# A change to a kernel

A Trainium2 kernel in raw Bass. Each change is traced through the code before it is run; then its result is given, and at the end why.

## The inputs

From the reference program:

~~~python
kernel_name = 'mk_gnn_preln_d2_gnn_r8_91cdb6'
~~~

The reference program's inputs, by name, type and shape:

~~~text
x: float32 [6250, 128]
src: int32 [206250]
dst: int32 [206250]
edge_attr_50: float32 [206250, 50]
edge_type_3: int32 [206250]
node_type_3: int32 [6250]
L0_gnn_emb_table: float32 [3, 128]
L0_gnn_W: float32 [3, 128, 128]
L0_gnn_att_src: float32 [3, 128]
L0_gnn_att_dst: float32 [3, 128]
L0_gnn_bias: float32 [3, 128]
L1_gnn_fW1: float32 [50, 128]
L1_gnn_fb1: float32 [128]
L1_gnn_fW2: float32 [128, 128]
L1_gnn_fb2: float32 [128]
L1_gnn_dW: float32 [128, 128]
L1_gnn_db: float32 [128]
L1_gnn_uW1: float32 [128, 128]
L1_gnn_ub1: float32 [128]
L1_gnn_uW2: float32 [128, 128]
L1_gnn_ub2: float32 [128]
~~~

## The kernel

This version passes the check below. Parts that the changes do not touch are left out, as marked.

~~~python
import numpy as np
import concourse.bass as bass
from concourse import mybir
from contextlib import ExitStack
N, D, NT, RBF = 6250, 128, 3, 50
E = 206250
P = 128
CH = 6
UE = CH * P
SL = 6
NU = -(-E // (UE * SL)) * SL
TURNS = NU // SL
# ... lines 13 to 16 left out
W = 32
KEYS = NT * W
G = 7
TILES = -(-N // P)
GROUPS = TILES // G
GN = G * P
NP = TILES * P
NW = NP + W
# ... lines 25 to 32 left out
i32, u16 = mybir.dt.int32, mybir.dt.uint16
ALU, ACT, AX = mybir.AluOpType, mybir.ActivationFunctionType, mybir.AxisListType
def gather(eng, out, table, idx, done):
    eng.indirect_dma_start(out=out, out_offset=None, in_=table[:, :],
                           in_offset=bass.IndirectOffsetOnAxis(ap=idx, axis=0)).then_inc(done, 16)
class Held:
    def __init__(self, nc, ctx):
        sb = lambda name, shape, dt=fp32: ctx.enter_context(nc.sbuf_tensor(name, shape, dt))
        self.cst = sb("cst", [P, 4 * P + KEYS + 1])
        c = self.cst
        self.ident = c[:, 0:P]
# ... lines 44 to 48 left out
        self.rows_w = sb("rows_w", [P, NT, 64])
        self.dst = sb("dst", [P, NU, CH], u16)
        self.key = sb("key", [P, NU, CH], bf16)
        self.ubase = sb("ubase", [P, NU])
        self.base = sb("base", [P, NU])
        self.base_i = sb("base_i", [P, NU], i32)
        self.wide = sb("wide", [P, 1])
# ... lines 56 to 61 stand in the diff
    c[:, P:2 * P] = 1
    c[32, 2 * P:3 * P] = -1
    c[:, 3 * P:4 * P] = SLOPE
    c[:, 4 * P:4 * P + KEYS] = np.arange(KEYS)
    c[:, 4 * P + KEYS] = np.arange(P)
    return c
def node_groups(body):
    def run(eng):
        body(0, 0, True)
        with eng.Fori(0, (GROUPS - 1) // 2) as i:
# ... lines 72 to 86 stand in the diff
        stats, moments = sb("stats", [P, G, 6]), sb("moments", [P, G, 2])
        dev, inv, shift, eps = sb("dev", [P, G]), sb("inv", [P, G]), sb("shift", [P, G]), sb("eps", [P, 1])
        ps_e, ps_x, ps_s, ps_l = pb("ps_e"), pb("ps_x"), pb("ps_s", 512), pb("ps_l", 1024)
        (cst_in, dst_in, typ_in, w_in, att_in, emb_in, nt_in) = (sem(k) for k in "cst_in dst_in typ_in w_in att_in emb_in nt_in".split())
        x_in, out_done, rows_free = ([sem(f"{k}{s}") for s in range(2)] for k in ("x_in", "out_done", "rows_free"))
        (s_lims, s_dst, s_turned, s_cols, s_spread, s_steps, s_weights, s_score, s_const, s_filled, s_onehot, s_emb, s_stats, s_var, s_dev,
         s_inv, s_shift, s_relu, s_feat, s_turn, s_xt, s_scores, s_acc, s_as, s_begun, s_blank) = (sem(k) for k in (
             "lims dst turned cols spread steps weights score const filled onehot emb stats var dev inv shift relu feat turn xt scores acc as begun blank").split())
        block = ctx.enter_context(nc.Block())
        @block.sync
        def _(sp):
            def types(g):
                sp.dma_start(nt_i[:, :], a["node_type_3"][0:1, bass.ds(g * GN, GN)].to_broadcast([3, GN])).then_inc(nt_in, 16)
            sp.dma_start(x[:, 0, :, :], a["x"][0, :, :, :]).then_inc(x_in[0], 16)
            types(0)
            sp.dma_start(emb[:, :], a["L0_gnn_emb_table"][:, :]).then_inc(emb_in, 16)
            sp.dma_start(h.cst[:, :], a["cst"][:, :]).then_inc(cst_in, 16)
            sp.dma_start(raw[:, :, :], a["dst"][:, :, :]).then_inc(dst_in, 16)
            sp.dma_start(x[:, 1, :, :], a["x"][1, :, :, :]).then_inc(x_in[1], 16)
            sp.dma_start(wt[:, :, :], a["w_t"][:, :, :]).then_inc(w_in, 16)
            sp.dma_start(att[:, :], a["att"][:, :]).then_inc(att_in, 16)
            sp.wait_ge(s_onehot, 1)
            types(1)
            sp.wait_ge(s_relu, 1)
            sp.dma_start(x[:, 0, :, :], a["x"][2, :, :, :]).then_inc(x_in[0], 16)
            sp.wait_ge(s_dst, 2)
            sp.dma_start(raw[:, :, :], a["edge_type_3"][:, :, :]).then_inc(typ_in, 16)
            with sp.Fori(0, (GROUPS - 3) // 2) as i:
                for k in range(2):
# ... lines 116 to 118 left out
                    sp.wait_ge(s_relu, g + 1)
                    sp.dma_start(x[:, s, :, :], a["x"][bass.ds(g + 2, 1), :, :, :].rearrange("o p t f -> (o p) t f")).then_inc(x_in[s], 16)
# ... lines 121 to 123 left out
        def _(pool):
            pool.sem_inc(rows_free[0], 1)
            pool.sem_inc(rows_free[1], 1)
            for k, (part, value) in enumerate(((state[0:64, :, NP:NW], 0.0), (acc[:, :, NP:NW], 0.0), (state[64:P, :, :], 1.0))):
                if k:
                    pool.wait_ge(s_filled, k)
                pool.memset(part, value).then_inc(s_filled, 1)
            pool.wait_ge(s_filled, 3)
            def store(g, s, count, first):
                if not first:
                    pool.wait_ge(out_done[1 - s], 16 * count)
                    pool.sem_inc(rows_free[1 - s], 1)
                pool.wait_ge(s_feat, g + 1)
                pool.wait_ge(s_as, g + 1)
                pool.dma_start(table[bass.ds(g * GN, GN), :].rearrange("(t p) r -> p t r", p=P), rows[:, s, :, :]).then_inc(out_done[s], 16)
# ... lines 139 to 144 left out
        def _(pe):
# ... lines 146 to 150 left out
            def turn(g, s):
                pe.wait_ge(s_feat, g + 1)
                for t in range(G):
                    last = nc.tensor.transpose(ps_x[:, t * P:(t + 1) * P], rows[:, s, t, 0:D], h.ident)
                last.then_inc(s_turn, 1)
# ... lines 156 to 219 left out
        def _(dve):
# ... lines 221 to 225 left out
            def turned(g, first):
# ... lines 227 to 296 left out
def start_pass(nc, dve, h, r, steps, key_ready, begun, rel, typ=None, less_key=None):
# ... lines 298 to 316 left out
    if less_key is not None:
        nc.vector.tensor_scalar(less_key, rel, -1.0, -STEP, ALU.add, ALU.mult).then_inc(key_ready, 1)
    else:
        nc.vector.tensor_scalar(h.key[:, :, :], rel, -1.0, None, ALU.add).then_inc(key_ready, 1)
# ... lines 321 to 347 left out
def load_indices(sp, a, h, idx, idx_in, gathered, landed, also=lambda r, i, v: None):
# ... lines 349 to 369 left out
def gather_units(pool, h, table, xg, width, idx, idx_in, gathered, xg_free, pool_turn):
    with pool.Fori(0, pass_count(pool, h)) as r:
        def turn(i, first, count):
            for s in range(count):
                if s % LOAD == 0:
                    pool.wait_ge(idx_in[s // LOAD], 16 * (r * TURNS + i + 1))
                pool.wait_ge(xg_free, r * UNITS + (XS if first else i * SL + s + 1))
                pool.sem_inc(pool_turn, 1)
                for c in range(chunks_of(i, s)):
                    k = s % LOAD * CH + c
                    gather(pool, xg[:, s, c, 0:width], table, idx[s // LOAD][:, k:k + 1], gathered[s])
# ... lines 381 to 387 stand in the diff
        sem = lambda name: ctx.enter_context(nc.semaphore("ae_" + name))
        idx = [sb(f"idx{v}", [P, LOAD * CH], i32) for v in range(LOADS)]
# ... lines 390 to 396 stand in the diff
        by_half = [e[:, q, :].rearrange("p (h k) -> p h k", h=2) for q in range(3)]
        rel = e[:, :, :].rearrange("p a k -> p (a k)")[:, 0:NU * CH].rearrange("p (u c) -> p u c", c=CH)
        upper = sb("upper", [P, CH * KEYS])
        high, high_k = sb("high", [P, KEYS]), sb("high_k", [KEYS, 1])
# ... lines 401 to 408 stand in the diff
        less_max, rescale = ([ps_m[b][:, k * KEYS:(k + 1) * KEYS] for b in range(2)] for k in range(2))
        idx_in = [sem(f"idx_in{v}") for v in range(LOADS)]
        gathered = [sem(f"gathered{s}") for s in range(XS)]
        landed, pool_turn, steps, key_ready, begun, rise_zero = (
            sem(k) for k in "landed pool_turn steps key_ready begun rise_zero".split())
# ... lines 414 to 433 stand in the diff
        @block.scalar
        def _(act):
            act.sem_inc(row_out, NT)
            with act.Fori(0, GROUPS) as g:
                for t in range(NT):
                    act.wait_ge(row_ps, g * NT + t + 1)
                    for k in range(2):
                        last = nc.scalar.copy(state[0:64, t, bass.ds(g * GN + k * (GN // 2), GN // 2)], row_banks[t][k][0:64, 0:GN // 2])
                    last.then_inc(row_out, 1)
            with act.Fori(0, pass_count(act, h)) as r:
# ... lines 444 to 448 left out
                def copy_sums(n, fresh):
# ... lines 450 to 452 left out
                    nc.scalar.copy(by_key[:, :], ps_k[0:KEYS, 0:D + 1]).then_inc(s_by_key, 1)
                def uppers(n):
                    act.wait_ge(s_masked, n)
                    nc.scalar.activation(upper[:, :].rearrange("p (h k) -> p h k", h=2), scores, ACT.Relu, scale=1.0 - SLOPE).then_inc(s_upper, 1)
                def raw(n, s, fresh):
# ... lines 458 to 461 left out
                    for c in range(CH):
                        last = nc.scalar.activation(scores[:, c // 3, c % 3 * KEYS:(c % 3 + 1) * KEYS], ps_c[:, 0:KEYS], ACT.Identity,
                                                    bias=sc[:, s % 2, c:c + 1])
# ... lines 465 to 469 left out
                def turn(i, first, count):
                    for s in range(count):
                        n = r * UNITS + i * SL + s + 1
                        lag1, lag2, lag3 = (not (first and s < k) for k in (1, 2, 3))
                        if lag1:
                            uppers(n - 1)
                        elsewhere(s, i * SL + s)
                        if lag3:
                            copy_sums(n - 3, first and s == 3)
                        if lag2:
                            exps(n - 2, s - 2)
                        raw(n, s, first and s == 0)
                        if lag2:
                            rescales(s - 2)
                act.wait_ge(key_ready, r + 1)
                turns(act, turn)
                n = (r + 1) * UNITS
                last, before = slot(UNITS - 1), slot(UNITS - 2)
                uppers(n)
                copy_sums(n - 2, False)
                exps(n - 1, before)
                rescales(before)
                copy_sums(n - 1, False)
# ... lines 493 to 498 stand in the diff
            with pe.Fori(0, GROUPS) as g:
                for t in range(NT):
                    pe.wait_ge(row_out, g * NT + t + 1)
                    for k in range(2):
                        last = nc.tensor.matmul(row_banks[t][k][0:64, 0:GN // 2], h.rows_w[:, t, :],
                                                acc[:, t, bass.ds(g * GN + k * (GN // 2), GN // 2)], start=True, stop=True)
                    last.then_inc(row_ps, 1)
            pe.wait_ge(row_out, NT * GROUPS + NT)
            pe.wait_ge(row_max, GROUPS)
            pe.wait_ge(rise_zero, 1)
            with pe.Fori(0, pass_count(pe, h)) as r:
                def sums(n, s, chunks, fresh, count=CH):
# ... lines 511 to 518 left out
                def back(n, fresh):
                    pe.wait_ge(s_by_key, n)
                    if not fresh:
                        pe.wait_ge(s_den, n - 1)
                    nc.tensor.transpose(ps_a[:, 0:KEYS], by_key[:, 0:D], h.ident[0:KEYS, 0:KEYS])
                    nc.tensor.matmul(ps_a[64:65, KEYS:2 * KEYS], by_key[:, D:D + 1], h.ident[0:KEYS, 0:KEYS], start=True, stop=True).then_inc(s_back, 1)
                def turned(n):
                    pe.wait_ge(s_high, n)
                    nc.tensor.transpose(ps_tz[0:KEYS, 0:P], high[:, :], h.ident).then_inc(s_turned, 1)
                def targets(n, base, fresh):
                    if not fresh:
                        pe.wait_ge(s_raw, n - 1)
                    nc.tensor.matmul(kv(ps_c[:, 0:KEYS]), h.ones[0:1, :], state[0:1, :, bass.ds(base, W)], start=True, stop=True).then_inc(s_dst, 1)
# ... lines 532 to 539 left out
                def turn(i, first, count):
                    base = bases(nc, mybir.EngineType.PE, h, i * SL, count)
                    for s in range(count):
                        n = r * UNITS + i * SL + s + 1
                        lag1, lag2, lag3 = (not (first and s < k) for k in (1, 2, 3))
                        if lag2:
                            highest_row(n - 2)
                        if lag3:
                            sums(n - 3, s - 3, range(0, CH // 2), first and s == 3)
                        if lag2:
                            maxima(n - 2, s - 2)
                        targets(n, base[s], first and s == 0)
                        if lag3:
                            sums(n - 3, s - 3, range(CH // 2, CH), False)
                            back(n - 3, first and s == 3)
                        if lag1:
                            turned(n - 1)
                pe.wait_ge(key_ready, r + 1)
                pe.sem_inc(begun, 1)
                turns(pe, turn)
# ... lines 560 to 562 left out
                sums(n - 2, slot(UNITS - 3), range(CH), False)
                maxima(n - 1, before)
                turned(n)
                back(n - 2, False)
                highest_row(n)
                sums(n - 1, before, range(CH), False)
                maxima(n, last)
# ... lines 570 to 575 stand in the diff
            with dve.Fori(0, pass_count(dve, h)) as r:
                def types(unit):
                    of = typ[:, bass.ds(unit, 1), :].rearrange("p o c -> p (o c)")
                    nc.vector.tensor_tensor(oh3[:, :, :], of.unsqueeze(2).to_broadcast([P, CH, NT]),
                                            h.iota[:, 0:NT].unsqueeze(1).to_broadcast([P, CH, NT]), ALU.is_equal).then_inc(s_oh, 1)
                def score(n, s, i):
                    dve.wait_ge(gathered[s], landed_by(r, i, s))
                    dve.wait_ge(s_oh, n)
                    nc.vector.tensor_tensor(pick[:, :, :], oh3[:, :, :], xg[:, s % XS, :, D + 1:ROW], ALU.mult).then_inc(s_pick, 1)
                    dve.wait_ge(s_pick, n)
                    nc.vector.tensor_reduce(out=sc[:, s % 2, :], in_=pick[:, :, :], op=ALU.add, axis=AX.X).then_inc(s_score, 1)
                def mask(n, s):
                    dve.wait_ge(s_raw, n)
                    nc.vector.scalar_tensor_tensor(out=scores, in0=off[:, s % 2, :, :].rearrange("p (h c) k -> p h (c k)", h=2), scalar=-1.0,
                                                   in1=scores, op0=ALU.mult, op1=ALU.add).then_inc(s_masked, 1)
                def leaky(n, s):
                    dve.wait_ge(s_upper, n)
                    nc.vector.scalar_tensor_tensor(out=by_half[s % 3], in0=scores, scalar=SLOPE, in1=upper[:, :].rearrange("p (h k) -> p h k", h=2),
                                                   op0=ALU.mult, op1=ALU.add).then_inc(s_leaky, 1)
# ... lines 595 to 597 left out
                def highest_key(n):
                    dve.wait_ge(s_turned, n)
# ... lines 600 to 609 left out
                def subtract(n, s):
                    dve.wait_ge(s_less, n)
                    nc.vector.tensor_tensor(by_chunk[s % 3], by_chunk[s % 3], less_max[s % 2].unsqueeze(1).to_broadcast([P, CH, KEYS]),
                                            ALU.add).then_inc(s_sub, 1)
                def scale(n, s, base, fresh, final):
                    win = bass.ds(base, W)
                    dve.wait_ge(s_rescale, n)
                    if not fresh:
                        dve.wait_ge(s_den, n - 1)
# ... lines 619 to 622 left out
                def add_sums(n, base, final):
# ... lines 624 to 628 left out
                    nc.vector.tensor_tensor(state[64:65, :, win], state[64:65, :, win], kv(ps_a[64:65, KEYS:2 * KEYS]), ALU.add).then_inc(s_den, 1)
# ... lines 630 to 650 left out
                def turn(i, first, count):
                    back = 0 if first else 4
                    base = bases(nc, mybir.EngineType.DVE, h, i * SL - back, count - 2 + back)
                    for s in range(count):
                        step(r * UNITS + i * SL + s + 1, s, i, i * SL + s, lambda k: base[s + back - k],
                             [k for k in range(5) if not first or k <= s], first)
                start_pass(nc, dve, h, r, steps, key_ready, begun, rel, typ, less_key[:, :, :])
                with dve.If(r < 1), dve.Fori(0, GROUPS) as g:
                    dve.wait_ge(row_out, NT * g + 2 * NT)
                    own = state[32:33, :, bass.ds(g * GN, GN)]
                    nc.vector.scalar_tensor_tensor(out=own, in0=own, scalar=SLOPE, in1=own, op0=ALU.mult, op1=ALU.max).then_inc(row_max, 1)
                turns(dve, turn)
                base = bases(nc, mybir.EngineType.DVE, h, UNITS - 4, 4)
                for q in range(4):
# ... lines 665 to 789 stand in the diff
            for g in range(GROUPS):
                act.wait_ge(s_var, g + 1)
                nc.scalar.activation(dev[:, :], moments[:, :, 1], ACT.Sqrt, bias=eps[:, :]).then_inc(s_dev, 1)
                act.wait_ge(s_shift, g + 1)
                if g > 1:
# ... lines 795 to 801 stand in the diff
                    if g:
                        act.wait_ge(s_hd, 2 * g - 1 + k)
# ... lines 804 to 814 stand in the diff
                    dve.wait_ge(stored[g % 2], 16 * (g // 2))
# ... lines 816 to 853 stand in the diff
        pb = lambda name, n=1024: ctx.enter_context(nc.psum_tensor("ce_" + name, [P, n], fp32))
        sem = lambda name: ctx.enter_context(nc.semaphore("ce_" + name))
        H = UE // 2
        fw1, fb1, fw2, fb2 = sb("fw1", [RBF, D]), sb("fb1", [D, 1]), sb("fw2", [D, D]), sb("fb2", [P, D])
        xg = sb("xg", [P, XS, CH, D])
        ea = sb("ea", [RBF, LOADS, LOAD * UE])
# ... lines 860 to 866 stand in the diff
        sem_landed = sem("landed")
        gathered = [sem(f"gathered{s}") for s in range(XS)]
        ea_in = [sem(f"ea_in{v}") for v in range(LOADS)]
        (w_in, pool_turn, steps, key_ready, begun, cleared, s_hid, s_act, s_flt, s_bias, s_msg, s_sum, s_acc) = (
            sem("c_" + k) for k in "w_in pool_turn steps key_ready begun cleared hid act flt bias msg sum acc".split())
        block = ctx.enter_context(nc.Block())
        @block.sync
        def _(sp):
# ... lines 875 to 877 left out
            sp.dma_start(fb2[:, :], a["L1_gnn_fb2"].rearrange("(o f) -> o f", o=1).to_broadcast([P, D])).then_inc(w_in, 16)
# ... lines 879 to 883 left out
            load_indices(sp, a, h, sources.idx, sources.idx_in, gathered, sem_landed, attributes)
        @block.scalar
        def _(act):
            act.wait_ge(w_in, 64)
            with act.Fori(0, pass_count(act, h)) as r:
                def turn(i, first, count):
                    for s in range(count):
                        n, b = r * UNITS + i * SL + s + 1, s % 2
                        act.wait_ge(s_hid, n + XS)
                        if not (first and s < 2):
                            act.wait_ge(s_flt, n - 2)
                        nc.scalar.activation(hid[:, b, :].rearrange("p (k e) -> p k e", k=2), ps_h[:, :].rearrange("p (k e) -> p k e", k=2)[:, :, 0:H],
                                             ACT.Silu, bias=fb1[:, :]).then_inc(s_act, 1)
# ... lines 897 to 901 left out
        def _(pe):
            pe.sem_inc(s_hid, XS)
            pe.wait_ge(w_in, 64)
            with pe.Fori(0, pass_count(pe, h)) as r:
# ... lines 906 to 913 left out
                def sums(n, s, fresh, count=CH):
# ... lines 915 to 920 left out
                def turn(i, first, count):
                    for s in range(count):
                        n = r * UNITS + i * SL + s + 1
                        if not (first and s < 1):
                            pe.wait_ge(s_act, n - 1)
                        if s % LOAD == 0:
                            pe.wait_ge(ea_in[s // LOAD], 16 * (r * TURNS + i + 1))
                        for k in range(2):
                            q = (2 * (s % LOAD) + k) * H
                            last = nc.tensor.matmul(ps_h[:, k * 512:k * 512 + H], fw1[:, :], ea[:, s // LOAD, q:q + H], start=True, stop=True)
                        last.then_inc(s_hid, 1)
                        if not (first and s < 1):
                            filters(n - 1, (s - 1) % SL, first and s < 3)
                        if not (first and s < 3):
                            sums(n - 3, (s - 3) % SL, first and s < 5)
# ... lines 936 to 942 left out
        def _(dve):
# ... lines 944 to 948 left out
            with dve.Fori(0, pass_count(dve, h)) as r:
# ... lines 950 to 966 left out
                def turn(i, first, count):
                    back = 0 if first else 4
                    base = bases(nc, mybir.EngineType.DVE, h, i * SL - back, count - 4 + back)
                    for s in range(count):
                        n, v = r * UNITS + i * SL + s + 1, (s - 1) % SL
                        if not (first and s < 4):
                            merge(n - 4, (s - 4) % SL, base[s + back - 4], first and s == 4)
                        if not (first and s < 1):
                            one_hot(i * SL + s - 1, v)
                            messages(n - 1, v, i if s else i - 1)
# ... lines 977 to 986 left out
class Update:
    def __init__(self, nc, ctx):
        sb = lambda name, shape: ctx.enter_context(nc.sbuf_tensor("up_" + name, shape, fp32))
        self.w1, self.b1, self.w2, self.b2 = sb("w1", [D, D]), sb("b1", [D, 1]), sb("w2", [D, D]), sb("b2", [P, D])
        self.loaded = ctx.enter_context(nc.semaphore("up_loaded"))
    def load(self, sp, a):
        sp.dma_start(self.w1[:, :], a["L1_gnn_uW1"][:, :]).then_inc(self.loaded, 16)
        sp.dma_start(self.b1[:, :], a["L1_gnn_ub1"].rearrange("(f o) -> f o", o=1)).then_inc(self.loaded, 16)
        sp.dma_start(self.w2[:, :], a["L1_gnn_uW2"][:, :]).then_inc(self.loaded, 16)
        sp.dma_start(self.b2[:, :], a["L1_gnn_ub2"].rearrange("(o f) -> o f", o=1).to_broadcast([P, D])).then_inc(self.loaded, 16)
def finish(nc, h, acc, update, y, out):
    with ExitStack() as ctx:
        sb = lambda name, shape, dt=fp32: ctx.enter_context(nc.sbuf_tensor("fi_" + name, shape, dt))
        pb = lambda name: ctx.enter_context(nc.psum_tensor("fi_" + name, [P, 1024], fp32))
        sem = lambda name: ctx.enter_context(nc.semaphore("fi_" + name))
        hid = sb("hid", [P, 2, GN])
        ps_u, ps_y = [pb(f"ps_u{s}") for s in range(2)], [pb(f"ps_y{s}") for s in range(2)]
        (out_done, s_u, s_hid, s_v, s_bias, s_y) = (sem(k) for k in "out_done u hid v bias y".split())
        half = GN // 2
        block = ctx.enter_context(nc.Block())
        @block.sync
        def _(sp):
            with sp.Fori(0, GROUPS) as g:
                sp.wait_ge(s_y, g + 1)
# ... lines 1011 to 1014 left out
        def _(pe):
# ... lines 1016 to 1020 left out
            def second_product(g, s, fresh):
                pe.wait_ge(s_hid, g + 1)
                if not fresh:
                    pe.wait_ge(s_y, g - 1)
# ... lines 1025 to 1027 left out
            pe.wait_ge(update.loaded, 64)
# ... lines 1029 to 1038 left out
        def _(act):
            act.wait_ge(update.loaded, 64)
            def hidden(g, s, fresh):
# ... lines 1042 to 1044 left out
                nc.scalar.activation(hid[:, s, :].rearrange("p (k n) -> p k n", k=2), ps_u[s][:, :].rearrange("p (k n) -> p k n", k=2)[:, :, 0:half],
                                     ACT.Silu, bias=update.b1[:, :]).then_inc(s_hid, 1)
# ... lines 1047 to 1053 left out
        def _(dve):
            dve.wait_ge(update.loaded, 64)
            def add_bias(g):
                of = y[:, bass.ds(g, 1), :, :].rearrange("p o t f -> p (o t) f")
                nc.vector.tensor_tensor(of, of, update.b2[:, :].unsqueeze(1).to_broadcast([P, G, D]), ALU.add).then_inc(s_bias, 1)
            def add_update(g, s):
                dve.wait_ge(s_v, g + 1)
                dve.wait_ge(s_bias, g + 1)
                of = y[:, bass.ds(g, 1), :, :].rearrange("p o t f -> p (o t f)")
                nc.vector.tensor_tensor(of, of, ps_y[s][:, 0:GN], ALU.add).then_inc(s_y, 1)
            add_bias(0)
            with dve.Fori(0, (GROUPS - 1) // 2) as i:
                for s in range(2):
                    add_bias(2 * i + s + 1)
                    add_update(2 * i + s, s)
            add_update(GROUPS - 1, 0)
# ... lines 1070 to 1086 stand in the diff
        finish(nc, h, messages, update, y, out)
def kernel(**inputs):
    import concourse.bacc as bacc
    from concourse.bass_utils import run_bass_kernel_spmd
    def padded(v, n, fill):
        return np.concatenate([v, np.full((n - v.shape[0],) + v.shape[1:], fill, v.dtype)])
    def by_unit(v, fill):
        return padded(np.asarray(v), EP, fill).reshape(NU, CH, P).transpose(0, 2, 1)
    given = {k: np.asarray(v) for k, v in inputs.items()}
    arrays = {k: given[k] for k in (
        "L0_gnn_emb_table", "L0_gnn_W", "L0_gnn_bias", "L1_gnn_fW1", "L1_gnn_fb1", "L1_gnn_fW2", "L1_gnn_fb2",
        "L1_gnn_dW", "L1_gnn_db", "L1_gnn_uW1", "L1_gnn_ub1", "L1_gnn_uW2", "L1_gnn_ub2")}
    arrays["cst"] = constants()
    arrays["x"] = padded(given["x"], NP, 0).reshape(GROUPS, G, P, D).transpose(0, 2, 1, 3)
    arrays["node_type_3"] = padded(given["node_type_3"], NP, 0).reshape(1, NP)
    src = by_unit(given["src"], 0).reshape(NU // LOAD, LOAD, P, CH).transpose(0, 2, 1, 3)
# ... lines 1103 to 1116 left out
~~~

## The check

Each version is built for the chip and then run in the instruction-level simulator with its race detector on. The run must end, and the outputs must be finite and agree with the reference within bounds. A version can fail by a data race, a semaphore race, a deadlock, NaN or inf, wrong values, a read of memory that it has not written, or a refusal by the build. The simulator fills memory that was never written with NaN and refuses most reads of bytes that still belong to an earlier tile.

## Change 1, to the kernel above

~~~diff
--- before.py
+++ after.py
@@ -56,6 +56,8 @@
         self.narrow = sb("narrow", [P, 1])
         self.passes = sb("passes", [P, 1], i32)
         self.sweep = sb("sweep", [P, 1])
+        self.plan = sb("plan", [P, NU, CH])
+        self.first_x = self.plan[:, :, :].rearrange("p u c -> p (u c)")[:, 0:GN].rearrange("p (t f) -> p t f", t=G)
 def constants():
     c = np.zeros((P, 4 * P + KEYS + 1), np.float32)
     c[:, 0:P] = np.eye(P)
@@ -72,15 +74,15 @@
             body(2 * i + 1, 1, False)
             body(2 * i + 2, 0, False)
     return run
-def prepare(nc, h, a, acc, state, typ, table):
+def prepare(nc, h, a, acc, state, typ, table, project):
     with ExitStack() as ctx:
         sb = lambda name, shape, dt=fp32: ctx.enter_context(nc.sbuf_tensor("pr_" + name, shape, dt))
         pb = lambda name, n=1024: ctx.enter_context(nc.psum_tensor("pr_" + name, [P, n], fp32))
         sem = lambda name: ctx.enter_context(nc.semaphore("pr_" + name))
-        raw = sb("raw", [P, NU, CH], i32)
+        raw = h.plan[:, :, :].bitcast(i32)
         lim, col = sb("lim", [P, 2, NU]), sb("col", [P, 2, 3])
         span, top = sb("span", [P, NU]), sb("top", [P, 1])
-        wt, att, emb = sb("wt", [P, NT, D]), sb("att", [P, 2 * NT]), sb("emb", [3, D])
+        wt, att, emb = project.w, sb("att", [P, 2 * NT]), sb("emb", [3, D])
         score = sb("score", [P, 2 * NT])
         nt_i, nt1h = sb("nt_i", [3, GN], i32), sb("nt1h", [3, GN])
         x, relu, rows, xt = sb("x", [P, 2, G, D]), sb("relu", [P, G, D]), sb("rows", [P, 2, G, ROW]), sb("xt", [P, GN])
@@ -381,7 +383,7 @@
         turns(pool, turn)
 XS = 6
 assert XS == SL
-def attention_edges(nc, h, a, acc, state, typ, table, den, project):
+def attention_edges(nc, h, a, acc, state, typ, table, project):
     with ExitStack() as ctx:
         sb = lambda name, shape, dt=fp32: ctx.enter_context(nc.sbuf_tensor("ae_" + name, shape, dt))
         pb = lambda name, n=512: ctx.enter_context(nc.psum_tensor("ae_" + name, [P, n], fp32))
@@ -390,7 +392,7 @@
         xg = sb("xg", [P, XS, CH, ROW])
         oh3, pick = sb("oh3", [P, CH, NT], bf16), sb("pick", [P, CH, NT])
         sc = sb("sc", [P, 2, CH])
-        less_key = sb("less_key", [P, NU, CH])
+        less_key = h.plan
         off = sb("off", [P, 2, CH, KEYS], bf16)
         e = sb("e", [P, 3, CH * KEYS])
         by_chunk = [e[:, q, :].rearrange("p (c k) -> p c k", c=CH) for q in range(3)]
@@ -401,8 +403,8 @@
         rise = sb("rise", [64, 2, KEYS])
         by_key = sb("by_key", [KEYS, D + 1])
         ps_tz, ps_c, ps_k, ps_a = (pb("ps_" + k) for k in "tz c k a".split())
-        ps_m = [pb(f"ps_m{b}") for b in range(2)]
-        ps_y = pb("ps_y", 1024)
+        ps_y = project.ring[:, 0:1024]
+        ps_m = [project.ring[:, 1024 + 512 * b:1536 + 512 * b] for b in range(2)]
         ps_z = ps_tz[:, P:P + KEYS]
         HALF = CH // 2 * KEYS
         scores = ps_y[:, :].rearrange("p (h k) -> p h k", h=2)[:, :, 0:HALF]
@@ -414,20 +416,24 @@
         (s_oh, s_pick, s_score, s_dst, s_raw, s_masked, s_upper, s_leaky, s_high, s_turned, s_highk, s_z, s_new, s_rise,
          s_less, s_rescale, s_sub, s_e, s_sum, s_by_key, s_back, s_scaled, s_den) = (sem("s_" + k) for k in (
              "oh pick score dst raw masked upper leaky high turned highk z new rise less rescale sub e sum by_key back scaled den").split())
-        row_ps, row_out, row_max, merged, den_out = (sem(k) for k in "row_ps row_out row_max merged den_out".split())
-        row_banks = (ps_a[:, :], ps_k[:, :]), (ps_y[:, 0:512], ps_y[:, 512:1024]), (ps_m[0][:, :], ps_m[1][:, :])
+        row_ps, row_out, row_max, merged = (sem(k) for k in "row_ps row_out row_max merged".split())
+        den_out = [sem(f"den_out{t}") for t in range(NT)]
+        row_banks = (ps_a[:, :], ps_k[:, :]), (ps_y[:, 0:512], ps_y[:, 512:1024]), (ps_m[0], ps_m[1])
         block = ctx.enter_context(nc.Block())
         def kv(ap):
             return ap.rearrange("p (t n) -> p t n", t=NT)
+        def den_row(eng, t):
+            eng.dma_start(project.den[0:TILES, t, :], state[64:65, t, 0:NP].rearrange("o (j p) -> o j p", p=P)).then_inc(den_out[t], 16)
         @block.sync
         def _(sp):
             first_indices(sp, a, idx, idx_in)
             project.load(sp, a)
             load_indices(sp, a, h, idx, idx_in, gathered, landed)
             sp.wait_ge(merged, 1)
+            den_row(sp, 0)
+            den_row(sp, 2)
             for t in range(NT):
-                sp.dma_start(den[:, t, :], state[64:65, t, 0:NP].rearrange("o (p c) -> o p c", p=P)).then_inc(den_out, 16)
-            sp.wait_ge(den_out, 16 * NT)
+                sp.wait_ge(den_out[t], 16)
         @block.gpsimd
         def _(pool):
             gather_units(pool, h, table, xg, ROW, idx, idx_in, gathered, s_sum, pool_turn)
@@ -493,6 +499,9 @@
                 exps(n, last)
                 rescales(last)
                 copy_sums(n, False)
+            act.wait_ge(merged, 1)
+            den_row(act, 1)
+            act.dma_start(h.first_x, a["x"][0, :, :, :]).then_inc(project.first_in, 16)
         @block.tensor
         def _(pe):
             pe.sem_inc(s_sum, XS)
@@ -570,6 +579,10 @@
                 back(n - 1, False)
                 sums(n, last, range(REST_CH), False, REST_CH)
                 back(n, False)
+            pe.wait_ge(project.loaded, 48)
+            pe.wait_ge(merged, 1)
+            for j in range(RING):
+                project.tile(nc, acc, j)
         @block.vector
         def _(dve):
             nc.vector.memset(rise[:, :, :], 0.0).then_inc(rise_zero, 1)
@@ -665,125 +678,136 @@
                     step((r + 1) * UNITS + q + 1, slot(UNITS) + q, None, None, lambda k: base[q + 4 - k], range(q + 1, 5), False, q + 1)
                 dve.wait_ge(s_den, (r + 1) * UNITS)
             dve.sem_inc(merged, 1)
+            dve.wait_ge(project.loaded, 48)
+            for t in range(1, NT):
+                nc.vector.tensor_tensor(project.bias[:, 0, :], project.bias[:, 0, :], project.bias[:, t, :], ALU.add).then_inc(project.summed, 1)
+                dve.wait_ge(project.summed, t)
+RING = 4
 class Project:
     def __init__(self, nc, ctx):
         sb = lambda name, shape: ctx.enter_context(nc.sbuf_tensor("pj_" + name, shape, fp32))
-        self.w, self.dw = sb("w", [P, NT, D]), sb("dw", [P, D])
-        self.loaded = ctx.enter_context(nc.semaphore("pj_loaded"))
+        self.w, self.dw, self.bias = sb("w", [P, NT, D]), sb("dw", [P, D]), sb("bias", [P, NT, D])
+        self.den = sb("den", [TILES, NT, P])
+        self.loaded, self.summed, self.first_in, self.tiles = (
+            ctx.enter_context(nc.semaphore("pj_" + k)) for k in "loaded summed first_in tiles".split())
     def load(self, sp, a):
         sp.dma_start(self.w[:, :, :], a["L0_gnn_W"].rearrange("t i o -> i t o")).then_inc(self.loaded, 16)
         sp.dma_start(self.dw[:, :], a["L1_gnn_dW"][:, :]).then_inc(self.loaded, 16)
+        sp.dma_start(self.bias[:, :, :], a["L0_gnn_bias"].rearrange("(o t) f -> o t f", o=1).to_broadcast([P, NT, D])).then_inc(self.loaded, 16)
+    def part(self, j, t):
+        at = j % RING * 512 + t * P
+        return self.ring[:, at:at + P]
+    def tile(self, nc, acc, j):
+        for t in range(NT):
+            last = nc.tensor.matmul(self.part(j, t), acc[:, t, j * P:(j + 1) * P], self.w[:, t, :], start=True, stop=True)
+        last.then_inc(self.tiles, 1)
 class Sources:
     def __init__(self, nc, ctx):
         self.idx = [ctx.enter_context(nc.sbuf_tensor(f"ce_idx{v}", [P, LOAD * CH], i32)) for v in range(LOADS)]
         self.idx_in = [ctx.enter_context(nc.semaphore(f"ce_idx_in{v}")) for v in range(LOADS)]
 HALVES = ((0, 4), (4, G))
-def finish_attention(nc, h, a, acc, den, rden, table, y, project, sources):
+RUNS = ((0, 1), (2, 3), (4, 5, 6))
+def part_counts():
+    order = [(g * G + k, t) for g in range(GROUPS) for run in RUNS for t in range(NT) for k in run]
+    return {part: n + 1 for n, part in enumerate(order)}
+def finish_attention(nc, h, a, acc, table, y, project, sources):
     with ExitStack() as ctx:
         sb = lambda name, shape, dt=fp32: ctx.enter_context(nc.sbuf_tensor("fa_" + name, shape, dt))
         pb = lambda name: ctx.enter_context(nc.psum_tensor("fa_" + name, [P, 1024], fp32))
         sem = lambda name: ctx.enter_context(nc.semaphore("fa_" + name))
-        r, bias, total, db = sb("r", [P, NT, NP // P]), sb("bias", [P, NT, D]), sb("total", [P, 2, D]), sb("db", [P, D])
-        inv_den, att = sb("inv_den", [P, 2, NT, GN]), sb("att_sum", [P, 2, NT, GN])
+        r, db = sb("r", [P, NT, TILES]), sb("db", [P, D])
         x, relu, hd = sb("x", [P, 3, G, D]), sb("relu", [P, 2, G, D]), sb("hd", [P, 2, G, D])
         stats, moments = sb("stats", [P, G, 6]), sb("moments", [P, G, 2])
         dev, inv, shift, eps = sb("dev", [P, G]), sb("inv", [P, G]), sb("shift", [P, G]), sb("eps", [P, 1])
         ht = sb("ht", [P, GN])
-        ps_o, ps_h, ps_m = [pb(f"ps_o{s}") for s in range(2)], pb("ps_h"), pb("ps_m")
-        x_in, d_in, stored = ([sem(f"{k}{s}") for s in range(n)] for k, n in (("x_in", 3), ("d_in", 2), ("stored", 2)))
-        (s_inverted, rden_out, biases_in, epsilon, s_bias, s_xb, s_att, s_out, s_x1, s_stats, s_var,
+        ps_h, ps_m = pb("ps_h"), pb("ps_m")
+        ps_den = ps_m[:, 0:NT * TILES].rearrange("p (t j) -> p t j", t=NT)
+        x_in, stored = ([sem(f"{k}{s}") for s in range(n)] for k, n in (("x_in", 3), ("stored", 2)))
+        (s_den, s_inverted, db_in, epsilon, s_xb, s_part, s_stats, s_var,
          s_dev, s_inv, s_shift, s_relu, s_y, s_turned, s_ht, s_hd, s_hdc) = (sem(k) for k in (
-             "inverted rden_out biases_in eps bias xb att out x1 stats var dev inv shift relu y "
-             "turned ht hd hdc").split())
+             "den inverted db_in eps xb part stats var dev inv shift relu y turned ht hd hdc").split())
+        parts = part_counts()
         block = ctx.enter_context(nc.Block())
+        def rows(g):
+            return x[:, g % 3, :, :] if g else h.first_x
         @block.sync
         def _(sp):
-            def load_den(g):
-                if g > 1:
-                    sp.wait_ge(s_att, g - 1)
-                sp.dma_start(inv_den[:, g % 2, :, :], rden[:, g * GN:(g + 1) * GN].rearrange("(o t) n -> o t n", o=1).to_broadcast([P, NT, GN])).then_inc(d_in[g % 2], 16)
             def load_x(g):
-                if g > 2:
+                if g > 3:
                     sp.wait_ge(s_y, g - 2)
                 sp.dma_start(x[:, g % 3, :, :], a["x"][g, :, :, :]).then_inc(x_in[g % 3], 16)
-            sp.dma_start(bias[:, :, :], a["L0_gnn_bias"].rearrange("(o t) f -> o t f", o=1).to_broadcast([P, NT, D])).then_inc(biases_in, 16)
-            sp.dma_start(db[:, :], a["L1_gnn_db"].rearrange("(o f) -> o f", o=1).to_broadcast([P, D])).then_inc(biases_in, 16)
-            load_x(0)
-            sp.wait_ge(s_inverted, 1)
-            sp.dma_start(rden.rearrange("t (p c) -> p t c", p=P), r[:, :, :]).then_inc(rden_out, 16)
+            def store(g):
+                sp.wait_ge(s_hdc, g + 1)
+                sp.dma_start(table[g * GN:(g + 1) * GN, :].rearrange("(t p) r -> p t r", p=P), hd[:, g % 2, :, :]).then_inc(stored[g % 2], 16)
             load_x(1)
             load_x(2)
+            sp.dma_start(db[:, :], a["L1_gnn_db"].rearrange("(o f) -> o f", o=1).to_broadcast([P, D])).then_inc(db_in, 16)
+            load_x(3)
             first_indices(sp, a, sources.idx, sources.idx_in)
-            sp.wait_ge(rden_out, 16)
             for g in range(GROUPS):
-                load_den(g)
-                if g >= 3:
-                    load_x(g)
+                store(g)
+                if g + 4 < GROUPS:
+                    load_x(g + 4)
+            for s in range(2):
+                sp.wait_ge(stored[s], 16 * ((GROUPS + 1 - s) // 2))
         @block.gpsimd
         def _(pool):
             def add_bias(g):
-                pool.wait_ge(x_in[g % 3], 16 * (g // 3) + 16)
-                nc.gpsimd.tensor_tensor(x[:, g % 3, :, :], x[:, g % 3, :, :], total[:, 1, :].unsqueeze(1).to_broadcast([P, G, D]), ALU.add).then_inc(s_xb, 1)
+                if g:
+                    pool.wait_ge(x_in[g % 3], 16 * ((g - 1) // 3) + 16)
+                else:
+                    pool.wait_ge(project.first_in, 16)
+                for a0, a1 in HALVES:
+                    nc.gpsimd.tensor_tensor(rows(g)[:, a0:a1, :], rows(g)[:, a0:a1, :],
+                                            project.bias[:, 0, :].unsqueeze(1).to_broadcast([P, a1 - a0, D]), ALU.add).then_inc(s_xb, 1)
             def add_relu(g):
-                for k in range(2):
-                    pool.wait_ge(s_relu, 2 * g + k + 1)
-                nc.gpsimd.tensor_tensor(y[:, g, :, :], x[:, g % 3, :, :], relu[:, g % 2, :, :], ALU.add).then_inc(s_y, 1)
-            def store(g):
-                pool.wait_ge(s_hdc, g + 1)
-                pool.dma_start(table[g * GN:(g + 1) * GN, :].rearrange("(t p) r -> p t r", p=P), hd[:, g % 2, :, :]).then_inc(stored[g % 2], 16)
-            pool.wait_ge(s_bias, 2)
-            for g in range(3):
+                pool.wait_ge(s_relu, 2 * g + 2)
+                nc.gpsimd.tensor_tensor(y[:, g, :, :], rows(g), relu[:, g % 2, :, :], ALU.add).then_inc(s_y, 1)
+            pool.wait_ge(project.summed, NT - 1)
+            for g in range(4):
                 add_bias(g)
             for g in range(GROUPS - 1):
                 add_relu(g)
-                if g + 3 < GROUPS:
+                if 0 < g < GROUPS - 3:
                     add_bias(g + 3)
-                store(g)
-            store(GROUPS - 1)
-            add_relu(GROUPS - 1)
-            for s in range(2):
-                pool.wait_ge(stored[s], 16 * ((GROUPS + 1 - s) // 2))
         @block.tensor
         def _(pe):
-            def projected(g, half):
-                a0, a1 = HALVES[half]
-                if half == 0:
-                    pe.wait_ge(s_att, g + 1)
-                    if g > 1:
-                        pe.wait_ge(s_x1, g - 1)
+            def projected(j):
+                if j >= RING:
+                    pe.wait_ge(s_part, parts[j - RING, NT - 1])
+                project.tile(nc, acc, j)
+            def turn(g, k):
+                a0, a1 = HALVES[k]
+                pe.wait_ge(s_relu, 2 * g + k + 1)
+                if g:
+                    pe.wait_ge(s_ht, 2 * g - 1 + k)
                 for j in range(a0, a1):
-                    for t in range(NT):
-                        last = nc.tensor.matmul(ps_o[g % 2][:, j * P:(j + 1) * P], att[:, g % 2, t, j * P:(j + 1) * P], project.w[:, t, :],
-                                                start=(t == 0), stop=(t == NT - 1))
-                if half:
-                    last.then_inc(s_out, 1)
-            def turn(g):
-                for k, (a0, a1) in enumerate(HALVES):
-                    pe.wait_ge(s_relu, 2 * g + k + 1)
-                    if g:
-                        pe.wait_ge(s_ht, 2 * g - 1 + k)
-                    for j in range(a0, a1):
-                        last = nc.tensor.transpose(ps_h[:, j * P:(j + 1) * P], relu[:, g % 2, j, :], h.ident)
-                    last.then_inc(s_turned, 1)
+                    last = nc.tensor.transpose(ps_h[:, j * P:(j + 1) * P], relu[:, g % 2, j, :], h.ident)
+                last.then_inc(s_turned, 1)
             def messages(g):
                 for k, (a0, a1) in enumerate(HALVES):
                     pe.wait_ge(s_ht, 2 * g + k + 1)
                     if g:
                         pe.wait_ge(s_hdc, g)
+                    else:
+                        pe.wait_ge(s_inverted, 2)
                     for j in range(a0, a1):
                         last = nc.tensor.matmul(ps_m[:, j * P:(j + 1) * P], ht[:, j * P:(j + 1) * P], project.dw[:, :], start=True, stop=True)
                     last.then_inc(s_hd, 1)
-            pe.wait_ge(project.loaded, 32)
-            for g in range(2):
-                for half in range(2):
-                    projected(g, half)
+            for t in range(NT):
+                last = nc.tensor.transpose(ps_den[:, t, :], project.den[:, t, :], h.ident[0:TILES, 0:TILES])
+            last.then_inc(s_den, 1)
+            for j in range(RING, G):
+                projected(j)
             for g in range(GROUPS):
-                turn(g)
-                if g + 2 < GROUPS:
-                    projected(g + 2, 0)
+                more = range((g + 1) * G, min(g + 2, GROUPS) * G)
+                for j in more[:-1]:
+                    projected(j)
+                turn(g, 0)
+                for j in more[-1:]:
+                    projected(j)
+                turn(g, 1)
                 messages(g)
-                if g + 2 < GROUPS:
-                    projected(g + 2, 1)
         @block.scalar
         def _(act):
             act.wait_ge(epsilon, 1)
@@ -795,7 +819,7 @@
                     act.wait_ge(s_y, g - 1)
                 for a0, a1 in HALVES:
                     for j in range(a0, a1):
-                        last = nc.scalar.activation(relu[:, g % 2, j, :], x[:, g % 3, j, :], ACT.Relu, bias=shift[:, j:j + 1], scale=inv[:, j:j + 1])
+                        last = nc.scalar.activation(relu[:, g % 2, j, :], rows(g)[:, j, :], ACT.Relu, bias=shift[:, j:j + 1], scale=inv[:, j:j + 1])
                     last.then_inc(s_relu, 1)
                 for k, (a0, a1) in enumerate(HALVES):
                     act.wait_ge(s_turned, 2 * g + k + 1)
@@ -804,11 +828,17 @@
                     nc.scalar.copy(ht[:, a0 * P:a1 * P], ps_h[:, a0 * P:a1 * P]).then_inc(s_ht, 1)
         @block.vector
         def _(dve):
-            def normalise_sums(g):
-                dve.wait_ge(d_in[g % 2], 16 * (g // 2) + 16)
-                if g > 1:
-                    dve.wait_ge(s_out, g - 1)
-                nc.vector.tensor_tensor(att[:, g % 2, :, :], acc[:, :, g * GN:(g + 1) * GN], inv_den[:, g % 2, :, :], ALU.mult).then_inc(s_att, 1)
+            def combine(g, run):
+                for t in range(NT):
+                    for k in run:
+                        j = g * G + k
+                        if t == 0:
+                            dve.wait_ge(project.tiles, j + 1)
+                            dve.wait_ge(s_xb, 2 * g + (1 if k < HALVES[0][1] else 2))
+                        else:
+                            dve.wait_ge(s_part, parts[j, t - 1])
+                        nc.vector.scalar_tensor_tensor(out=rows(g)[:, k, :], in0=project.part(j, t), scalar=r[:, t, j:j + 1], in1=rows(g)[:, k, :],
+                                                       op0=ALU.mult, op1=ALU.add).then_inc(s_part, 1)
             def store_messages(g):
                 dve.wait_ge(s_hd, 2 * g + 2)
                 if g > 1:
@@ -816,38 +846,43 @@
                 nc.vector.tensor_tensor(hd[:, g % 2, :, :], ps_m[:, 0:GN].rearrange("p (t f) -> p t f", t=G),
                                         db[:, :].unsqueeze(1).to_broadcast([P, G, D]), ALU.add).then_inc(s_hdc, 1)
             def group(g):
-                dve.wait_ge(s_xb, g + 1)
-                dve.wait_ge(s_out, g + 1)
-                xf = x[:, g % 3, :, :].rearrange("p t f -> p (t f)")
-                nc.vector.tensor_tensor(xf, xf, ps_o[g % 2][:, 0:GN], ALU.add).then_inc(s_x1, 1)
-                dve.wait_ge(s_x1, g + 1)
-                for j in range(G):
-                    last = nc.vector.bn_stats(stats[:, j, :], x[:, g % 3, j, :])
+                for run in RUNS:
+                    for k in run:
+                        dve.wait_ge(s_part, parts[g * G + k, NT - 1])
+                        last = nc.vector.bn_stats(stats[:, k, :], rows(g)[:, k, :])
                 last.then_inc(s_stats, 1)
                 dve.wait_ge(s_stats, g + 1)
                 for j in range(G):
                     last = nc.vector.bn_aggr(moments[:, j, :], stats[:, j, :])
                 last.then_inc(s_var, 1)
+                if g == 0:
+                    nc.vector.reciprocal(r[:, :, G:TILES], ps_den[:, :, G:TILES]).then_inc(s_inverted, 1)
+                    dve.wait_ge(db_in, 16)
+                    dve.wait_ge(s_inverted, 2)
+                if g + 1 < GROUPS:
+                    combine(g + 1, RUNS[0])
                 dve.wait_ge(s_dev, g + 1)
                 nc.vector.reciprocal(inv[:, :], dev[:, :]).then_inc(s_inv, 1)
                 dve.wait_ge(s_inv, g + 1)
                 nc.vector.scalar_tensor_tensor(out=shift[:, :], in0=moments[:, :, 0], scalar=-1.0, in1=inv[:, :],
                                                op0=ALU.mult, op1=ALU.mult).then_inc(s_shift, 1)
-                if g + 2 < GROUPS:
-                    normalise_sums(g + 2)
                 if g:
                     store_messages(g - 1)
-            nc.vector.reciprocal(r[:, :, :], den[:, :, :]).then_inc(s_inverted, 1)
+                if g + 1 < GROUPS:
+                    for run in RUNS[1:]:
+                        combine(g + 1, run)
             nc.vector.memset(eps[:, :], EPS).then_inc(epsilon, 1)
-            dve.wait_ge(biases_in, 32)
-            nc.vector.tensor_tensor(total[:, 0, :], bias[:, 0, :], bias[:, 1, :], ALU.add).then_inc(s_bias, 1)
-            dve.wait_ge(s_bias, 1)
-            nc.vector.tensor_tensor(total[:, 1, :], total[:, 0, :], bias[:, 2, :], ALU.add).then_inc(s_bias, 1)
-            normalise_sums(0)
-            normalise_sums(1)
+            dve.wait_ge(s_den, 1)
+            nc.vector.reciprocal(r[:, :, 0:G], ps_den[:, :, 0:G]).then_inc(s_inverted, 1)
+            dve.wait_ge(s_inverted, 1)
+            for run in RUNS:
+                combine(0, run)
             for g in range(GROUPS):
                 group(g)
-            store_messages(GROUPS - 1)
+            g = GROUPS - 1
+            dve.wait_ge(s_relu, 2 * g + 2)
+            nc.vector.tensor_tensor(y[:, g, :, :], rows(g), relu[:, g % 2, :, :], ALU.add)
+            store_messages(g)
 def convolution_edges(nc, h, a, acc, update, table, sources):
     with ExitStack() as ctx:
         sb = lambda name, shape, dt=fp32: ctx.enter_context(nc.sbuf_tensor("ce_" + name, shape, dt))
@@ -860,7 +895,7 @@
         hid = sb("hid", [P, 2, UE])
         msg = sb("msg", [P, 3, CH, D])
         hot = sb("hot", [P, 3, CH, W])
-        rel = sb("rel", [P, NU, CH])
+        rel = h.plan
         ps_h = pb("ps_h")
         ps_f = [pb(f"ps_f{b}") for b in range(2)]
         ps_a = [pb(f"ps_a{b}", 512) for b in range(2)]
@@ -1070,17 +1105,17 @@
 def program(nc, a, out):
     table0 = nc.dram_tensor("table0", (NP, ROW), fp32).ap()
     table1 = nc.dram_tensor("table1", (NP, D), fp32).ap()
-    rden = nc.dram_tensor("rden", (NT, NP), fp32).ap()
     with ExitStack() as ctx:
         h = Held(nc, ctx)
         sums = ctx.enter_context(nc.sbuf_tensor("sums", [P, NT, NW], fp32))
-        den = ctx.enter_context(nc.sbuf_tensor("den", [P, NT, NP // P], fp32))
         project, sources = Project(nc, ctx), Sources(nc, ctx)
-        with nc.sbuf_tensor("state", [P, NT, NW], fp32) as state, nc.sbuf_tensor("typ", [P, NU, CH], bf16) as typ:
-            prepare(nc, h, a, sums, state, typ, table0)
-            attention_edges(nc, h, a, sums, state, typ, table0, den, project)
-        y = ctx.enter_context(nc.sbuf_tensor("y", [P, GROUPS, G, D], fp32))
-        finish_attention(nc, h, a, sums, den, rden, table1, y, project, sources)
+        with ExitStack() as banks:
+            with nc.sbuf_tensor("state", [P, NT, NW], fp32) as state, nc.sbuf_tensor("typ", [P, NU, CH], bf16) as typ:
+                prepare(nc, h, a, sums, state, typ, table0, project)
+                project.ring = banks.enter_context(nc.psum_tensor("ring", [P, 512 * RING], fp32))
+                attention_edges(nc, h, a, sums, state, typ, table0, project)
+            y = ctx.enter_context(nc.sbuf_tensor("y", [P, GROUPS, G, D], fp32))
+            finish_attention(nc, h, a, sums, table1, y, project, sources)
         update = Update(nc, ctx)
         messages = sums[:, 0, :]
         convolution_edges(nc, h, a, messages, update, table1, sources)
~~~

### Trace

1. The hunks, in diff order.
- `Held`: new `plan` [P, NU, CH], and `first_x` as a view of its first GN words.
- `prepare`: `raw` is `h.plan` bitcast, `wt` is `project.w`.
- `attention_edges`: `less_key = h.plan`; `ps_y` and `ps_m` are slices of `project.ring`; `den_out` becomes three semaphores; `den_row` goes to SP and ACT; ACT loads `first_x`; PE computes four tiles; DVE sums the biases.
- `Project`: `bias`, `den` [49, 3, 128], `loaded`, `summed`, `first_in`, `tiles`, `part`, `tile`.
- `finish_attention`: rewritten around a ring of four PSUM banks, with `s_part` and `s_xb`. The DRAM round trip through `rden` goes.
- `convolution_edges`: `rel = h.plan`.
- `program`: `ring` allocated after `prepare`, and `y` after `state`.

2. Constants. NU = 45·6 = 270, so a `plan` row holds 1620 words. TILES = 49, GROUPS = 7, GN = 896, NP = 6272, NW = 6304. 896 ≤ 1620, so `first_x` lies inside `plan`.

3. SBUF in `prepare`, in bytes.
- `sums` and `state` 151296, `typ` 3240.
- Held: 2436+768+3240+3240+3·1080+16+6480 = 19420. The five hidden lines match the other five regions of `cst`, so they look like views.
- Project: 1536+512+1536+1536 = 5120. Sources' indices: 144 if LOAD·LOADS = 6.
- Running total 179220.
- Locals: 2160+24+1080+4+24+512+24+3584+3584+7168+3584+7392+3584+312 = 33036, with ROW = D+1+NT = 132.
- Total 212256 against about 212,800, so about 550 bytes stay free.
- If small tensors are rounded to 32 bytes, about 450 more are used and it still fits. This is narrow.

4. SBUF in `attention_edges`: 179220+144+19008+156+2304+6912+2304+384+4+768+516 = 211720, leaving about 1,100. `finish_attention` drops `inv_den` and `att` and is far below. Convolution sums to roughly 183 KB.

5. PSUM. Attention: four 512-word tensors plus `ring`, 2048 words = four banks, total 8. Finish: `ps_h` 2, `ps_m` 2, `ring` 4, total 8. `prepare` uses 7 before `ring` exists. `banks` closes before convolution.

6. Does `first_x` overwrite `less_key` while it is read? ACT issues it after `act.wait_ge(merged, 1)`. DVE gives `merged` after `dve.wait_ge(s_den, (r + 1) * UNITS)`, at the end of the chain mask, exp, sums, copy, back, merge of every unit. Any reader feeding that chain has finished. The hidden body of `elsewhere` precedes `raw(n)` on ACT, and DVE waits `s_raw`.

7. Do the early tiles hit live PSUM? PE waits `project.loaded` 48 (three DMAs of 16) and `merged`. Scores in banks 0 and 1 and maxima in banks 2 and 3 have had their last ACT and DVE readers by then. `acc` is final too: the last `state[64:65]` add carries `s_den`, and DVE is a strict FIFO.

8. Denominators. The three rows carry `den_out[0..2]`, and SP waits 16 on each before its block ends, so `y` may take the bytes of `state`. Source [1, 49, 128] stays within one partition row; destination is 49 partitions of 128. The PE transpose gives `ps_den[p, t, j]`, the denominator of node j·128+p. `scalar=r[:, t, j:j + 1]` then scales that node's row of `acc_t.T @ w_t`, which equals scaling before the projection. All 147 columns lie in one bank.

9. Bias: DVE waits 48, adds, waits `summed` 1, adds, waits 2. Pool waits NT-1 = 2. The sum is complete.

10. `part_counts` against DVE order. Group 0: run (0,1) gives tiles 0 and 1 final counts 5 and 6; run (2,3) gives 11 and 12; run (4,5,6) gives 19, 20, 21. `combine` loops t outside and k inside, which is the same order. In `group(g)` it calls RUNS[0], later RUNS[1:], for g+1, so the sequence stays monotone.

11. Ring reuse. `projected(4)` waits 5, `projected(5)` 6, `projected(6)` 11. Tile j shares a bank only with j-4, whose t = 2 read is last, so no write meets a read in one bank.

12. Could PE and DVE lock? At g = 0 PE runs tiles 7..12. Tile 11 waits for tile 7 and tile 12 for tile 8, both in `combine(1, RUNS[0])`, which needs only tiles 7 and 8 computed. Those waited for tiles 3 and 4, done. Next `turn(0, 0)` waits `s_relu` 1, and DVE gives `s_shift` with no further tile. Tile 13 waits for tile 9, in RUNS[1], which follows with tiles 9 and 10 ready. RUNS[2] needs tiles 11, 12, 13. At g = 3 the same shape holds: `store_messages(2)` wants `s_hd` 6, given by `messages(2)` an iteration earlier. At g = 6 `more` is empty.

13. x slots. Group 0 uses `first_x`, so `load_x(3)` into slot 0 needs no wait. `load_x(4)` waits `s_y` 2, group 1's last use of slot 1. Pool's waits: g = 3 slot 0, 16; g = 4 slot 1, 32; g = 6 slot 0, 32. All match the loads. `add_bias(4)` comes after `add_relu(1)`, which supplies `s_y` 2. SP reaches that load after `store(0)`, with `s_hdc` 1 from group 1, before group 3 combines group 4. Loads 5 and 6 have similar slack.

14. `s_xb` rises by two per group; the waits 2g+1 for k < 4 and 2g+2 otherwise fit HALVES. In-place t = 1 and t = 2 adds wait on the previous part.

15. `ps_m`: `messages(0)` overwrites `ps_den` only after `s_inverted` 2, given in `group(0)` before anything that depends on it. `r[:, :, 7:49]` is awaited before `combine(1)`. Is `inv` rewritten under ACT? `s_dev` g+1 follows ACT's relu of g-1 on a strict FIFO.

16. Tail: `s_y` reaches 6, and no wait exceeds 5. DVE writes `y[:, 6]` after `s_relu` 14. Stores end at 64 and 48, as SP waits. `store_messages(6)` needs `stored[0]` 48, from g = 0, 2, 4.

17. Operands: `scalar_tensor_tensor` has one PSUM tensor input, as VectorE allows (the Trainium skill's PSUM page). Pool touches only SBUF. `plan` in convolution is rewritten in a later block.

18. No fault emerges. The riskiest new access is the write of the ring banks at the end of attention, closed by `pe.wait_ge(merged, 1)`; later reuse is closed by `pe.wait_ge(s_part, parts[j - RING, NT - 1])`. The remaining doubt is the space in `prepare`, about 550 bytes before rounding. The forecast is a pass.

Verdict before the run: it passes the check (chance of passing: 84 in 100).

### Result

The version passed the check. It also gave the right result on a Trainium2 chip.

## Why change 1 passed

A near version deadlocked:

~~~text
DeadlockException: Deadlock detected!
simulate(): machine quiescent with 31 timeline(s) still parked — deadlock:
  The program has branches, so an instruction said to be still to come may never run.
  Core 0: DVE is stuck at I-4665 (TensorScalarPtr, kernel.py:841): fa_xb (Sem198) is 12 and must be >= 13. Everything found on this core that adds to it has run; PL I-3735 (TensorTensor, kernel.py:761) is the last in program order.
  Core 0: PE is stuck at I-4025 (Matmult, kernel.py:702): fa_part (Sem199) is 126 and must be >= 131. DVE I-4665 (TensorScalarPtr, kernel.py:841) would add 1, but 
~~~

From that version to this one:

~~~diff
--- before.py
+++ after.py
@@ -769,7 +769,6 @@
             for g in range(GROUPS - 1):
                 add_relu(g)
-                if g + 4 < GROUPS and g:
+                if 0 < g < GROUPS - 3:
                     add_bias(g + 3)
-            pool.wait_ge(s_y, GROUPS - 1)
         @block.tensor
         def _(pe):
@@ -883,7 +882,6 @@
             g = GROUPS - 1
             dve.wait_ge(s_relu, 2 * g + 2)
-            nc.vector.tensor_tensor(y[:, g, :, :], rows(g), relu[:, g % 2, :, :], ALU.add).then_inc(s_y, 1)
+            nc.vector.tensor_tensor(y[:, g, :, :], rows(g), relu[:, g % 2, :, :], ALU.add)
             store_messages(g)
-            dve.wait_ge(s_y, GROUPS)
 def convolution_edges(nc, h, a, acc, update, table, sources):
     with ExitStack() as ctx:
~~~

The delicate place is the Pool queue's supply of biased rows. `combine` adds onto `rows(g)` only after `dve.wait_ge(s_xb, 2 * g + (1 if k < HALVES[0][1] else 2))`. Each `add_bias` gives two increments, one per entry of HALVES. Four calls run up front, for groups 0 to 3. The guard `0 < g < GROUPS - 3` then admits g = 1, 2, 3, so groups 4, 5 and 6 follow. Seven calls give 14 increments, and group 6 needs 13 and 14.

The near version's guard `g + 4 < GROUPS and g` admits only g = 1 and 2. Group 6 is never biased, so the count stops at 6·2 = 12. The message says this: `fa_xb` "is 12 and must be >= 13", with everything found that adds to it already run. DVE stops at the first `scalar_tensor_tensor` of group 6 after 6·21 = 126 parts. PE needs 131, which is `parts[42, 2]`, the wait before tile 46 reuses tile 42's bank. PE is therefore a consequence, not a second fault.

The rule comes from the code and the message: a wait needs increments that add up to at least its target.

The trace in hindsight. The forecast was right. Steps 12 to 14 decided it, with a gap: step 14's "`s_xb` rises by two per group" never evaluates the guard to show that group 6 gets its call, though step 13 counts the load for "g = 6 slot 0, 32". Step 11 is false in "shares a bank only with j-4": `j % RING` puts every fourth tile in one bank, so tile 8 shares with 0, 4, 12 and so on. The conclusion holds, because each reuse waits for its predecessor in turn. Steps 6 and 7 rested on left-out lines (the body of `elsewhere`, part of `add_sums`), and step 3's "If small tensors are rounded" on a guess. The result settles that the version builds and fits.

To carry over. When a software-pipelined loop issues its first items up front and the rest under a guard, evaluate the guard for each trip and compare total increments with the last group's wait target.
